# A change to a kernel

A Trainium2 kernel in raw Bass for eight cores. Each change is traced through the code before it is run; then its result is given, and at the end why.

## The inputs

From the reference program:

~~~python
kernel_name = 'mk_prb_d2_jaxref_1024_1e7640'
~~~

The reference program's inputs, by name, type and shape, before any split over the cores:

~~~text
L0_attn_x: float32 [8, 2048, 1024]
L0_attn_W_in: float32 [2048, 1024]
L0_attn_W_state: float32 [128, 1024]
L0_attn_W_dt: float32 [128, 1024]
L0_attn_b_dt: float32 [128]
L0_attn_A_log: float32 [128]
L0_attn_W_C: float32 [1024, 128]
L0_attn_D: float32 [1024]
L0_attn_W_out: float32 [1024, 1024]
L0_ffn_gate_w: float32 [8, 1024]
L0_ffn_w_gate: float32 [4096, 1024]
L0_ffn_w_up: float32 [4096, 1024]
L0_ffn_w_down: float32 [1024, 4096]
L0_ffn_A1: float32 [8, 16, 1024]
L0_ffn_B1: float32 [8, 4096, 16]
L0_ffn_A3: float32 [8, 16, 1024]
L0_ffn_B3: float32 [8, 4096, 16]
L0_ffn_A2: float32 [8, 16, 4096]
L0_ffn_B2: float32 [8, 1024, 16]
L1_attn_log_lambda: float32 [1024]
L1_attn_b_w: float32 [1024, 1024]
L1_attn_b_b: float32 [1024]
L1_attn_c_w: float32 [1024, 1024]
L1_attn_c_b: float32 [1024]
L1_ffn_gate_w: float32 [16, 1024]
L1_ffn_w1: float32 [16, 1024, 512]
L1_ffn_w2: float32 [16, 512, 1024]
L1_ffn_w3: float32 [16, 1024, 512]
L1_ffn_ws1: float32 [1024, 1024]
L1_ffn_ws2: float32 [1024, 1024]
L1_ffn_ws3: float32 [1024, 1024]
~~~

## The kernel

This version passes the check below. Parts that the changes do not touch are left out, as marked.

~~~python
import numpy as np
from contextlib import ExitStack
import concourse.bass as bass
import concourse.mybir as mybir
# ... lines 5 to 10 stand in the diff
AX = mybir.AxisListType
T = 2048
D = 1024
NT = T // 128
NTB = 4
NDC = 8
NFC = 32
E0, E1, R = 8, 16, 16
# ... lines 19 to 24 stand in the diff
    def __init__(self, handle, at):
        self.handle, self.at, self.total = handle, at, 0
    def inc(self, key, by=1):
        self.total += by
        self.at[key] = self.total
        return self.handle, by
    def val(self, key):
        return self.handle, self.at.get(key, 1)
# ... lines 33 to 35 left out
def _prep_weights(ins):
# ... lines 37 to 51 left out
    for k, nm in enumerate(("L0_ffn_w_gate", "L0_ffn_w_up")):
        wg = ins[nm].reshape(32, 128, 8, 128)
        st[:, :, k * 1024:(k + 1) * 1024] = wg.transpose(0, 3, 2, 1).reshape(32, 128, 1024)
    for k, nm in enumerate(("L0_ffn_B1", "L0_ffn_B3")):
# ... lines 56 to 77 left out
    v[:, 26] = 1e-5
# ... lines 79 to 89 stand in the diff
    return {k: np.ascontiguousarray(a, dtype=f) for k, a in w.items()}
_W_SHAPES = {
    "wun": [128, 8192], "wga": [128, 8192], "wsd": [128, 2048], "wc": [128, 1024],
    "wot": [128, 8192], "a13": [128, 2048], "gw0": [128, 64], "gw1": [128, 128],
# ... lines 94 to 100 stand in the diff
    values = {}
    _program(values)
    return _program(values)
def _program(values):
    nc = bass.Bass("TRN2", target_bir_lowering=False)
    x = nc.dram_tensor("x", [T, D], F32, kind="ExternalInput").ap()
    W = {nm: nc.dram_tensor(nm, sh, F32, kind="ExternalInput").ap()
         for nm, sh in _W_SHAPES.items()}
    out = nc.dram_tensor("out", [T, D], F32, kind="ExternalOutput").ap()
# ... lines 110 to 116 stand in the diff
    m_sp = nc.dram_tensor("m_sp", [128, 2048], BF16, kind="Internal").ap()
    w0_sp = nc.dram_tensor("w0_sp", [128, 1024], F32, kind="Internal").ap()
    with ExitStack() as ctx:
        def sem(nm):
            return Count(ctx.enter_context(nc.semaphore(nm)), values.setdefault(nm, {}))
        top = 16512
        O_XNT = top
        O_WD = O_XNT + 32 * KB
        O_R = O_WD + 64 * KB
        O_STR = O_R + 64 * KB
# ... lines 127 to 129 left out
        O_RING = O_W0 + 4 * KB
        O_B2 = O_RING + 7 * KB
        O_XST1 = O_B2 + 2 * KB
        O_XNB1 = O_XST1 + 4 * KB
        O_SMALL = O_XNB1 + 2 * KB
        def at(nm, off, shape, dt=BF16):
            return nc.alloc_sbuf_tensor_at(nm, shape, dt, offset=off)
# ... lines 137 to 181 left out
        MM = [MALL[:, 1024 * k:1024 * k + 1024] for k in range(2)]
# ... lines 183 to 188 left out
        XST = [at("XST0", O_RING, [128, D], F32), at("XST1", O_XST1, [128, D], F32)]
        XNB = [at("XNB0", O_RING + 4 * KB, [128, D]), at("XNB1", O_XNB1, [128, D])]
# ... lines 191 to 208 stand in the diff
        PR = at("PR1", OG + 3 * KB, [128, 4, NT, 16], F32)
        PROD = at("PROD1", OG + 7 * KB, [128, 4, NT, 16], F32)
# ... lines 211 to 213 left out
        OG2 = OG + 11 * KB + 512
# ... lines 215 to 220 left out
        RK = at("RK1", OG2 + 1152, [128, 4, NT], F32)
        STK = at("STK1", OG2 + 1408, [128, 4, NT], F32)
# ... lines 223 to 248 stand in the diff
        VC = {"bdt": 0, "alog": 1, "dcol": 2, "ll": 10, "bb": 18, "eps": 26, "negrate": 27,
              "lam": 28, "oml": 36, "omlbb": 44, "t0": 52, "t1": 53, "rank16": 56, "rank8": 64,
              "rank4": 68}
        def vc(nm, w=1, j=0):
# ... lines 253 to 255 left out
        con_v = sem("constants_by_vector")
# ... lines 257 to 263 stand in the diff
        rs_ready = sem("rstd_step")
# ... lines 265 to 303 left out
        ac_ready = sem("act_ready")
        zm_v = sem("z_mixed")
        xp_in = [sem(f"x1p_tile_in{i}") for i in range(2)]
        dn_full = sem("down_in_psum")
# ... lines 308 to 312 left out
        xt1_full = sem("xn1_transposed_in_psum")
# ... lines 314 to 321 stand in the diff
        h_ready = sem("h_scanned")
        log1_full = sem("logits1_in_psum")
        log1_kept = sem("logits1_kept")
        g1_v = sem("gating1_step_by_vector")
# ... lines 326 to 333 stand in the diff
        ss_ready = sem("shared_silu_ready")
        sa_ready = sem("shared_act_ready")
        ew_in = [sem(f"expert_weights_in{i}") for i in range(NS)]
        xr_in = [sem(f"block_rows_in{i}") for i in range(2)]
        rt_full = sem("block_rows_transposed_in_psum")
        rt_ready = sem("block_rows_transposed")
        e1_full = sem("expert_h1_in_psum")
        e3_full = sem("expert_h3_in_psum")
        es_ready = sem("expert_silu_ready")
        ea_ready = sem("expert_rows_act_ready")
        at_full = sem("expert_act_transposed_in_psum")
# ... lines 345 to 353 stand in the diff
        def U(h, fc, tb2):
            return (h * NFC + fc) * 2 + tb2
        NU = 2 * NFC
        def sync_program(sync):
            sync.dma_start(out=vcon[:, :], in_=W["vcon"]).then_inc(*con_in.inc("vcon", 16))
            sync.dma_start(out=ident[:, :], in_=W["ident"]).then_inc(*con_in.inc("ident", 16))
# ... lines 360 to 368 left out
            for i in range(NT):
# ... lines 370 to 372 left out
                if i + 4 < NT:
                    sync.wait_ge(*xp_out[i % 4].val(i))
                    sync.dma_start(out=XS[i % 4][:, :], in_=x[(i + 4) * 128:(i + 5) * 128, :]
# ... lines 376 to 388 stand in the diff
                    sync.dma_start(out=XST[t % 2][:, :], in_=x1p[i * 128:(i + 1) * 128, :]
                                   ).then_inc(*xp_in[t % 2].inc(i, 16))
                if h == 1:
                    sync.wait_ge(*x1_out[1].val(7))
                    sync.wait_ge(*xn1_ready.val(7))
                    sync.wait_ge(*xn_out[1].val(7))
                load_x1p(1)
                sync.wait_ge(*ac_ready.val(U(h, NFC - 1, 1)))
                sync.wait_ge(*zz_full.val((U(h, NFC - 1, 1), 1)))
                sync.wait_ge(*zm_v.val((h, 1, 5)))
                load_x1p(0)
                if h == 0:
# ... lines 401 to 408 stand in the diff
                    sync.dma_start(out=x1d[i * 128:(i + 1) * 128, :], in_=XST[t % 2][:, :]
                                   ).then_inc(*x1_out[t % 2].inc(i, 16))
                    sync.wait_ge(*xn1_ready.val(i))
                    sync.dma_start(out=xnd[i * 128:(i + 1) * 128, :], in_=XNB[t % 2][:, :]
                                   ).then_inc(*xn_out[t % 2].inc(i, 16))
                    if t + 2 < 8:
                        sync.wait_ge(*x1_out[t % 2].val(i))
                        load_x1p(t + 2)
                if h == 0:
# ... lines 418 to 457 stand in the diff
                               ).then_inc(*p_out[i % 2].inc(i, 16))
                sync.wait_ge(*p_out[i % 2].val(i))
# ... lines 460 to 470 stand in the diff
                               in_=W["wd"][:, fc * 1024:(fc + 2) * 1024]).then_inc(*wd_in.inc(0, 16))
        def cast_expert(pool, n):
            e, (nm, off) = n // 3, (("w1", 0), ("w3", 4096), ("w2", 8192))[n % 3]
            pool.dma_start(out=wcat[e * 128:(e + 1) * 128, off:off + 4096], in_=W[nm][e]
                           ).then_inc(*wcat_out.inc(0, 16))
        def load_expert(pool, s, j):
            b = s * SL + j
            pool.indirect_dma_start(out=EW[s][:, :], out_offset=None, in_=wcat,
# ... lines 479 to 488 stand in the diff
# ... lines 489 to 491 left out
            pool.dma_start(out=WC[:, :], in_=W["wc"]).then_inc(*w_in["wc"].inc(0, 16))
# ... lines 493 to 511 left out
            for h in range(2):
                for fc in range(NFC):
                    n = h * NFC + fc
                    if n >= 3:
                        p = n - 3
                        pool.wait_ge(*zz_full.val((U(p // NFC, p % NFC, 1), 1)))
# ... lines 518 to 521 left out
                        if h == 0 and fc == 7:
                            for i in range(4):
# ... lines 524 to 572 stand in the diff
# ... lines 573 to 659 left out
            for n, (ec, tb) in enumerate(XB_ORDER):
                act.wait_ge(*xb_full.val(n))
# ... lines 662 to 666 left out
# ... lines 667 to 692 stand in the diff
                    act.activation(ES[p % 2][:, :], PS[1 + p % 2][:, :], AF.Silu).then_inc(*es_ready.inc(p))
# ... lines 694 to 705 stand in the diff
            if n >= 3:
                act.wait_ge(*a_ready.val(n - 3))
            if n == 4 * NFC:
                act.wait_ge(*x1_out[0].val(6))
                act.wait_ge(*xn_out[0].val(6))
            act.activation(SR[n % 3][:, :], PS[i % 2][:, :], AF.Silu).then_inc(*s_ready.inc(n))
        def ln1_scalar(act, i):
# ... lines 713 to 720 left out
# ... lines 721 to 728 stand in the diff
        def tensor_program(pe):
# ... lines 730 to 741 left out
            def fold():
                pe.wait_ge(*w_in["wsd"].val(0))
                pe.wait_ge(*w_in["wun"].val(0))
                for k in range(4):
                    for q in range(2):
                        dc = 2 * k + q
# ... lines 748 to 999 left out
        def layer1(pe):
# ... lines 1001 to 1009 left out
# ... lines 1010 to 1029 stand in the diff
                    m = pe.matmul(PS[ic % 2][:, :], lhsT=WS1[:, dc, ic * 128:(ic + 1) * 128],
                                  rhs=XNT[:, dc, tb * 512:(tb + 1) * 512], start=dc == 0, stop=dc == 7)
                m.then_inc(*s1_full.inc((tb, ic)))
# ... lines 1033 to 1039 stand in the diff
            def rows_transposed(p):
                pe.wait_ge(*xr_in[p % 2].val(p))
# ... lines 1042 to 1048 stand in the diff
                m.then_inc(*rt_full.inc(p))
            def first(p, lo, bank, full):
                w = EW[p % NS]
                for dc in range(8):
                    m = pe.matmul(PS[bank][:, :], lhsT=XRT[p % 2][:, dc, :],
# ... lines 1054 to 1062 stand in the diff
                        pe.wait_ge(*es_ready.val(p - 2))
                    first(p, 0, 1 + p % 2, e1_full)
                if p > 0:
                    pe.wait_ge(*ea_ready.val(p - 1))
                    if p >= 2:
                        pe.wait_ge(*at_ready.val(p - 2))
                    for ic in range(4):
# ... lines 1070 to 1103 stand in the diff
            vec.wait_ge(*con_in.val("ident"))
# ... lines 1105 to 1108 left out
            vec.tensor_tensor(vc("t1"), vc("t1"), vc("t0"), OP.add).then_inc(*con_v.inc("softplus"))
# ... lines 1110 to 1303 left out
        def down_vector(vec, h):
# ... lines 1305 to 1321 left out
            for t in range(8):
# ... lines 1323 to 1325 left out
                for dh in range(2):
                    n = 2 * i + dh
                    cols = slice(dh * 512, dh * 512 + 512)
# ... lines 1329 to 1349 left out
        def layer1_vector(vec):
            vec.wait_ge(*log1_full.val(15))
            vec.tensor_copy(SC[:, 0:8, :], LG1[:, :, :]).then_inc(*log1_kept.inc("h0"))
# ... lines 1353 to 1386 stand in the diff
                                   OP.mult, OP.add).then_inc(*h_ready.inc(ec))
        def top4(vec):
            def step(nm, instr):
                instr.then_inc(*g1_v.inc(nm))
                vec.wait_ge(*g1_v.val(nm))
# ... lines 1392 to 1423 left out
                step(("X", k), vec.scalar_tensor_tensor(CU[:, :, :], PR[:, k, :, :], -4.0, CU[:, :, :],
                                                        OP.mult, OP.add))
            step("sel", vec.tensor_scalar(SELB[:, :, :], CU[:, :, :], 0.0, None, OP.is_lt))
        def places(vec):
            def step(nm, instr):
                instr.then_inc(*g1_v.inc(nm))
# ... lines 1430 to 1436 stand in the diff
                                           first_rows.unsqueeze(1).broadcast_to([128, 16, 16]), OP.is_gt))
            step("blocks", vec.tensor_reduce(NBK[:, :], NBT[:, :, :], AX.X, OP.add))
            step("ends", vec.tensor_tensor_scan(END[:, :], one.broadcast_to([128, 16]), NBK[:, :], 0.0,
                                                OP.mult, OP.add))
            step("starts", vec.tensor_tensor(STA[:, :], END[:, :], NBK[:, :], OP.subtract))
            ranks = PS[5][:, 0:256].rearrange("p (t e) -> p t e", t=NT, e=16)
            step("rk0", vec.tensor_tensor(PROD[:, :, :, :], PR[:, :, :, :], of_slot(ranks), OP.mult))
            step("rk1", vec.tensor_reduce(RK[:, :, :], PROD[:, :, :, :], AX.X, OP.add))
            step("st0", vec.tensor_tensor(PROD[:, :, :, :], PR[:, :, :, :],
                                          STA[:, :].unsqueeze(1).unsqueeze(1).broadcast_to([128, 4, NT, 16]),
# ... lines 1447 to 1452 stand in the diff
            same = NEQ[:, :, :].rearrange("p s j -> p (s j)")
            step("eb0", vec.tensor_tensor(EBT[:, :, :], END[:, :].unsqueeze(1).broadcast_to([128, NB, 16]),
                                          block.unsqueeze(2).broadcast_to([128, NB, 16]), OP.is_le))
            step("eb", vec.tensor_reduce(flat, EBT[:, :, :], AX.X, OP.add))
            step("first", vec.memset(NEQ[:, :, 0:1], 0.0))
            step("same", vec.tensor_tensor(NEQ[:, :, 1:SL], EB[:, :, 1:SL], EB[:, :, 0:SL - 1], OP.is_equal))
            step("row", vec.tensor_scalar(flat, flat, 128.0, part, OP.mult, OP.add))
            step("wix", vec.scalar_tensor_tensor(WIX[:, :], same, float(NOT_IN), flat, OP.mult, OP.add))
        def shared_vector(vec, tb):
            if tb == 0:
                vec.wait_ge(*xb_full.val(31))
                vec.wait_ge(*h_ready.val(7))
            for ic in range(8):
# ... lines 1466 to 1472 stand in the diff
            x_ = XT[i % 2]
            for dh in range(2):
# ... lines 1475 to 1489 stand in the diff
            block.sync(sync_program)
            block.scalar(scalar_program)
# ... lines 1492 to 1507 left out
~~~

## The check

Each version is built for the chip and then run in the instruction-level simulator with its race detector on. The run must end, and the outputs must be finite and agree with the reference within bounds. A version can fail by a data race, a semaphore race, a deadlock, NaN or inf, wrong values, a read of memory that it has not written, or a refusal by the build. The simulator fills memory that was never written with NaN and refuses most reads of bytes that still belong to an earlier tile.

## Change 1, to the kernel above

~~~diff
--- before.py
+++ after.py
@@ -5,6 +5,7 @@
 from concourse.bass_utils import run_bass_kernel_spmd
 F32 = mybir.dt.float32
 BF16 = mybir.dt.bfloat16
+F16 = mybir.dt.float16
 U32 = mybir.dt.uint32
 AF = mybir.ActivationFunctionType
 OP = mybir.AluOpType
@@ -19,6 +20,7 @@
 KB = 1024
 NS, SL = 4, 20
 NB = NS * SL
+NP = NB - 1
 NOT_IN = 8192
 DT_TOP = float(np.log(np.expm1(10.0)))
 class Count:
@@ -79,11 +81,12 @@
     v[:, 56:72] = np.arange(16, 0, -1)
     w["vcon"] = v
     w["ident"] = np.eye(128, dtype=f)
-    g = np.zeros((128, 128), f)
+    g = np.zeros((128, 192), f)
     g[:, 0:16] = 128 * np.arange(16)
-    g[:, 16:96] = np.arange(80)
-    g[:, 96] = np.arange(128)
-    g[:, 97] = 1
+    g[:, 16] = np.arange(128)
+    g[:, 17] = 1
+    g[:, 32:48] = 128 * np.arange(16)[None, :] + np.arange(128)[:, None]
+    g[:, 64:192] = np.arange(128)
     w["gcon"] = g
     w["tri"] = np.triu(np.ones((128, 128), f), 1)
     w["ones"] = np.ones((128, 128), f)
@@ -94,7 +97,7 @@
     "st": [32, 128, 2432], "wd": [128, 32768], "b2": [128, 1024],
     "bw": [128, 8192], "cw": [128, 8192], "ws1": [128, 8192], "ws3": [128, 8192],
     "ws2": [128, 8192], "w1": [16, 128, 4096], "w3": [16, 128, 4096],
-    "w2": [16, 128, 4096], "cb": [1, 1024], "gcon": [128, 128], "tri": [128, 128],
+    "w2": [16, 128, 4096], "cb": [1, 1024], "gcon": [128, 192], "tri": [128, 128],
     "ones": [128, 128], "vcon": [128, 80], "ident": [128, 128],
 }
 def build():
@@ -110,7 +113,6 @@
     x1p = nc.dram_tensor("x1p", [T, D], F32, kind="Internal").ap()
     x1d = nc.dram_tensor("x1d", [T, D], F32, kind="Internal").ap()
     xnd = nc.dram_tensor("xnd", [T, D], BF16, kind="Internal").ap()
-    xsd = nc.dram_tensor("xsd", [NB * 128, D], BF16, kind="Internal").ap()
     ysd = nc.dram_tensor("ysd", [NB * 128, D], F32, kind="Internal").ap()
     wcat = nc.dram_tensor("wcat", [E1 * 128, 12288], BF16, kind="Internal").ap()
     xa_sp = nc.dram_tensor("xa_sp", [128, 4096], BF16, kind="Internal").ap()
@@ -191,18 +193,14 @@
         BW = at("BW", O_STR, [128, 8, 1024])
         V = [at(f"V{i}", O_R + 8 * KB * i, [128, T], F32) for i in range(4)]
         H1 = at("H1", O_R + 32 * KB, [128, 8, T])
-        WS1 = at("WS1", O_WD, [128, 8, 1024])
-        WS3 = at("WS3", O_WD + 16 * KB, [128, 8, 1024])
-        XN1 = at("XN1", O_WD + 32 * KB, [128, NT, D])
-        SHA = [at(f"SHA{i}", (O_STR + 8 * KB * i) if i < 2 else (O_R + 8 * KB * i), [128, 8, 512])
-               for i in range(4)]
-        SS = [at(f"SS{i}", O_RING + KB * i, [128, 512]) for i in range(3)]
+        WS1 = at("WS1", O_STR + 22 * KB, [128, 8, 1024])
+        WS3 = at("WS3", O_WD + 48 * KB, [128, 8, 1024])
+        SHA = [at(f"SHA{i}", o, [128, 8, 512]) for i, o in enumerate(
+            (O_STR, O_XNT + 48 * KB, O_XNT + 72 * KB, O_XNT + 96 * KB))]
         LG1 = at("LG1", O_SMALL + 1472, [128, 8, 16], F32)
-        ZERO = at("ZERO", O_XNB1, [128, D])
-        GC = at("GC", O_RING + 6 * KB, [128, 128], F32)
-        TRI = at("TRI", O_RING + 6 * KB + 512, [128, 128])
-        ONE = at("ONE", O_RING + 6 * KB + 768, [128, 128])
-        OG = O_STR + 16 * KB
+        R1 = at("R1", O_WD, [128, 4, NT, 128], F16)
+        B1 = at("B1", O_WD + 16 * KB, [128, 4, NT, NB], F16)
+        OG = O_WD + 26 * KB
         SC = at("SC1", OG, [128, NT, 16], F32)
         CU = at("CU1", OG + KB, [128, NT, 16], F32)
         E1Q = at("EQ1", OG + 2 * KB, [128, NT, 16], F32)
@@ -223,26 +221,36 @@
         NBK = at("NBK1", OG2 + 1664, [128, 16], F32)
         END = at("END1", OG2 + 1728, [128, 16], F32)
         STA = at("STA1", OG2 + 1792, [128, 16], F32)
+        QQ = at("QQ1", OG2 + 1856, [128, 4, NT], F32)
+        RR = at("RR1", OG2 + 2112, [128, 4, NT], F32)
+        BL = at("BL1", OG2 + 2368, [128, 4, NT], F32)
         EB = at("EB1", OG2, [128, NS, SL], F32)
         NEQ = at("NEQ1", OG2 + 320, [128, NS, SL], F32)
+        OC = O_WD + 41 * KB
+        GC = at("GC", OC, [128, 192], F32)
+        TRI = at("TRI", OC + KB, [128, 128])
+        ONE = at("ONE", OC + KB + 256, [128, 128])
+        SS = [at(f"SS{i}", OC + (2 + i) * KB, [128, 512]) for i in range(3)]
         CK = at("CK1", O_SMALL + 1472, [128, 4, NT], F32)
         POS = at("POS1", O_SMALL + 1728, [128, 4, NT], U32)
         WIX = at("WIX1", O_SMALL + 2272, [128, NB], U32)
-        OS = (O_WD + 32 * KB, O_WD + 56 * KB, O_XNT + 40 * KB, O_XNT)
-        EW = [at(f"EW{i}", o, [128, 12288]) for i, o in enumerate(OS)]
-        OB = O_STR + 16 * KB
+        IDX = at("IDX1", O_XNB1 + 1280, [128, NB], U32)
+        EW = [at(f"EW{i}", O_WD + 24 * KB * i, [128, 12288]) for i in range(NS)]
+        OB = O_STR + 8 * KB
         XR = [at(f"XR{i}", OB + 2 * KB * i, [128, D]) for i in range(2)]
         XRT = [at(f"XRT{i}", OB + (4 + 2 * i) * KB, [128, 8, 128]) for i in range(2)]
         ES = [at(f"ES{i}", OB + (8 + i) * KB, [128, 512]) for i in range(2)]
         EA = [at(f"EA{i}", OB + (10 + i) * KB, [128, 512]) for i in range(2)]
         EAT = [at(f"EAT{i}", OB + (12 + i) * KB, [128, 4, 128]) for i in range(2)]
-        YB = [at(f"YB{i}", OB + (14 + 4 * i) * KB, [128, D], F32) for i in range(2)]
-        CB = at("CB", OB + 22 * KB, [128, D], F32)
-        CW = at("CW", O_XNT + 24 * KB, [128, 8, 1024])
-        WS2 = at("WS2", O_WD + 32 * KB, [128, 8, 1024])
-        XT = [at(f"XT{i}", O_WD + (48 + 4 * i) * KB, [128, D], F32) for i in range(2)]
-        YG = [at(f"YG{i}", (O_WD + (56 + 4 * i) * KB) if i < 6 else (O_XNT + (40 + 4 * (i - 6)) * KB),
-                 [128, D], F32) for i in range(12)]
+        YB = [at(f"YB{i}", O_STR + (38 + 2 * i) * KB, [128, 512], F32) for i in range(3)]
+        WS3B = at("WS3B", O_WD, [128, 8, 1024])
+        CW = at("CW", O_WD + 24 * KB, [128, 8, 1024])
+        WS2 = at("WS2", O_WD + 48 * KB, [128, 8, 1024])
+        NYG = 7
+        YG = [at(f"YG{i}", (O_WD + (72 + 4 * i) * KB) if i < 6 else OB, [128, D], F32) for i in range(NYG)]
+        XT = [at(f"XT{i}", OB + (4 + 4 * i) * KB, [128, D], F32) for i in range(2)]
+        CB = at("CB", O_STR + 38 * KB, [128, D], F32)
+        S2R = [at(f"SP{i}", O_STR + (42 + i) * KB, [128, 512]) for i in range(3)]
         PS = [ctx.enter_context(nc.psum_tensor(f"PS{i}", [128, 512], F32)) for i in range(8)]
         def pb(i):
             return PS[i][:, :].bitcast(BF16)
@@ -257,7 +265,7 @@
         idb_ready = sem("identity_cast")
         w_in = {nm: sem("in_" + nm) for nm in
                 ("gw0", "gw1", "wun", "wsd", "wga", "wc", "wot", "a13", "b2", "bw", "cw",
-                 "ws1", "ws3", "ws2", "tri", "ones")}
+                 "ws1", "ws3", "ws3b", "ws2", "tri", "ones")}
         wd_in = sem("in_wd")
         xs_in = [sem(f"x_tile_in{i}") for i in range(8)]
         x_stats = sem("x_stats")
@@ -314,8 +322,6 @@
         xnt1_ready = sem("xnt1_ready")
         x1_out = [sem(f"x1_stored{i}") for i in range(2)]
         xn_out = [sem(f"xn1_stored{i}") for i in range(2)]
-        zero_ready = sem("zeros_ready")
-        zeros_out = sem("rows_zeroed")
         wcat_out = sem("expert_weights_cast")
         xb_full = sem("xb_in_psum")
         v_ready = sem("v_ready")
@@ -326,8 +332,8 @@
         g1_s = sem("gating1_step_by_scalar")
         gcon_in = sem("routing_constants_in")
         rank_full = sem("ranks_in_psum")
-        xn1_in = sem("xn1_rows_in")
-        rows_out = sem("rows_scattered")
+        b1_ready = sem("blocks_one_hot")
+        inv_full = sem("tokens_of_rows_in_psum")
         cb_in = sem("c_b_in")
         s1_full = sem("shared_h1_in_psum")
         s3_full = sem("shared_h3_in_psum")
@@ -345,9 +351,9 @@
         at_ready = sem("expert_act_transposed")
         ey_full = sem("expert_out_in_psum")
         ey_ready = sem("expert_out_kept")
-        y_out = [sem(f"expert_out_stored{i}") for i in range(2)]
+        y_out = [sem(f"expert_out_stored{i}") for i in range(3)]
         xt_in = [sem(f"x1_tile_in{i}") for i in range(2)]
-        yg_in = [sem(f"expert_rows_in{i}") for i in range(12)]
+        yg_in = [sem(f"expert_rows_in{i}") for i in range(NYG)]
         p_full = sem("layer1_out_in_psum")
         p_v = sem("layer1_out_step")
         p_out = [sem(f"out_stored{i}") for i in range(2)]
@@ -376,13 +382,6 @@
                                    ).then_inc(*xs_in[i % 4].inc(("again", i + 4), 16))
             for i in range(4):
                 sync.wait_ge(*xp_out[i].val(12 + i))
-            sync.wait_ge(*zero_ready.val(0))
-            flat = xsd.rearrange("(p r) d -> p (r d)", p=128)
-            for c in range(10):
-                sync.dma_start(out=flat[:, c * 8192:(c + 1) * 8192].rearrange("p (r d) -> p r d", r=8, d=D),
-                               in_=ZERO[:, :].unsqueeze(1).broadcast_to([128, 8, D])
-                               ).then_inc(*zeros_out.inc(0, 16))
-            sync.wait_ge(*zeros_out.val(0))
             for h in range(2):
                 def load_x1p(t):
                     i = 8 * h + t
@@ -401,8 +400,6 @@
                     sync.wait_ge(*spill.val(("xa",)))
                     sync.dma_start(out=XAALL[:, :], in_=xa_sp).then_inc(*xa_in.inc(0, 16))
                     sync.dma_start(out=W0B[:, :], in_=w0_sp).then_inc(*w0_in.inc(0, 16))
-                else:
-                    sync.dma_start(out=GC[:, :], in_=W["gcon"]).then_inc(*gcon_in.inc(0, 16))
                 for t in range(8):
                     i = 8 * h + t
                     sync.wait_ge(*x1_ready.val(2 * i + 1))
@@ -418,40 +415,25 @@
                     sync.wait_ge(*dn_full.val(15))
                     sync.dma_start(out=MALL[:, :], in_=m_sp).then_inc(*m_in.inc(0, 16))
             sync.wait_ge(*dn_full.val(31))
-            sync.wait_ge(*xn_out[0].val(14))
-            sync.wait_ge(*xn_out[1].val(15))
-            for i in range(NT):
-                sync.dma_start(out=XN1[:, i, :], in_=xnd[i * 128:(i + 1) * 128, :]
-                               ).then_inc(*xn1_in.inc(0, 16))
-            sync.wait_ge(*rows_out.val(0))
-            sync.wait_ge(*g1_v.val("c"))
-            sync.wait_ge(*g1_v.val("wix"))
-            sync.wait_ge(*x1_out[0].val(14))
-            sync.wait_ge(*x1_out[1].val(15))
-            sync.wait_ge(*sa_ready.val(31))
-            sync.dma_start(out=CB[:, :], in_=W["cb"].broadcast_to([128, D])).then_inc(*cb_in.inc(0, 16))
-            def load_rows(p):
+            sync.dma_start(out=GC[:, :], in_=W["gcon"]).then_inc(*gcon_in.inc(0, 16))
+            for i in range(2):
+                sync.wait_ge(*x1_out[i].val(14 + i))
+                sync.wait_ge(*xn_out[i].val(14 + i))
+            for p in range(NP):
                 b = (p % NS) * SL + p // NS
-                sync.dma_start(out=XR[p % 2][:, :], in_=xsd[b * 128:(b + 1) * 128, :]
-                               ).then_inc(*xr_in[p % 2].inc(p, 16))
-            def store_rows(p):
-                b = (p % NS) * SL + p // NS
-                sync.wait_ge(*ey_ready.val((p, 1)))
-                sync.dma_start(out=ysd[b * 128:(b + 1) * 128, :], in_=YB[p % 2][:, :]
-                               ).then_inc(*y_out[p % 2].inc(p, 16))
-            load_rows(0)
-            load_rows(1)
-            for p in range(NB):
-                if p + 2 < NB:
-                    sync.wait_ge(*rt_full.val(p))
-                    load_rows(p + 2)
-                if p > 0:
-                    store_rows(p - 1)
-            store_rows(NB - 1)
-            sync.wait_ge(*ey_full.val((NB - 4, 1)))
+                for dh in range(2):
+                    n = 2 * p + dh
+                    sync.wait_ge(*ey_ready.val(n))
+                    sync.dma_start(out=ysd[b * 128:(b + 1) * 128, dh * 512:(dh + 1) * 512], in_=YB[n % 3][:, :]
+                                   ).then_inc(*y_out[n % 3].inc(n, 16))
+            sync.wait_ge(*ea_ready.val(NP - 1))
+            sync.wait_ge(*at_ready.val(NP - 1))
             for i in range(2):
                 sync.dma_start(out=XT[i][:, :], in_=x1d[i * 128:(i + 1) * 128, :]
                                ).then_inc(*xt_in[i].inc(i, 16))
+            for n in range(2 * NP - 3, 2 * NP):
+                sync.wait_ge(*y_out[n % 3].val(n))
+            sync.dma_start(out=CB[:, :], in_=W["cb"].broadcast_to([128, D])).then_inc(*cb_in.inc(0, 16))
             for i in range(NT):
                 sync.wait_ge(*p_v.val((i, "y3")))
                 sync.dma_start(out=out[i * 128:(i + 1) * 128, :], in_=XT[i % 2][:, :]
@@ -460,11 +442,11 @@
                 if i + 2 < NT:
                     sync.dma_start(out=XT[i % 2][:, :], in_=x1d[(i + 2) * 128:(i + 3) * 128, :]
                                    ).then_inc(*xt_in[i % 2].inc(i + 2, 16))
-        def load_w(pool, nm, dst, n, by):
+        def load_w(pool, nm, dst, n, by, signal=None):
             flat = dst[:, :, :].rearrange("p a b -> p (a b)")
             for c in range(0, n, by):
                 pool.dma_start(out=flat[:, c:c + by], in_=W[nm][:, c:c + by]
-                               ).then_inc(*w_in[nm].inc(0, 16))
+                               ).then_inc(*w_in[signal or nm].inc(0, 16))
         def load_wd(pool, lo, hi):
             for fc in range(lo, hi, 2):
                 pool.dma_start(out=WD[:, fc:fc + 2, :].rearrange("p a b -> p (a b)"),
@@ -479,10 +461,10 @@
                                     in_offset=bass.IndirectOffsetOnAxis(ap=WIX[:, b:b + 1], axis=0),
                                     bounds_check=last_row[0], oob_is_err=False
                                     ).then_inc(*ew_in[s].inc(j, 16))
+        CAST_AT = list(range(14, NFC, 3)) + list(range(NFC + 4, 2 * NFC, 3))
         last_row = []
         def gpsimd_program(pool):
             last_row.append(pool.to_reg(E1 * 128 - 1))
-            pool.memset(ZERO[:, :], 0.0).then_inc(*zero_ready.inc(0))
             pool.wait_ge(*xs_in[3].val(3))
             load_w(pool, "wsd", WSD, 2048, 2048)
             load_w(pool, "wun", WUN, 8192, 2048)
@@ -524,49 +506,79 @@
                                 pool.wait_ge(*xp_out[i].val(12 + i))
                         if h == 0 and 7 <= fc < 11:
                             load_wd(pool, 24 + 2 * (fc - 7), 26 + 2 * (fc - 7))
-                        if 12 <= n < 60:
-                            cast_expert(pool, n - 12)
+                        if n in CAST_AT:
+                            cast_expert(pool, CAST_AT.index(n))
+                        if n == NFC + 2:
+                            for t in range(8):
+                                pool.wait_ge(*dn_full.val(2 * t + 1))
+                                cast_expert(pool, len(CAST_AT) + 2 * t)
+                                cast_expert(pool, len(CAST_AT) + 2 * t + 1)
             pool.wait_ge(*zz_full.val((U(1, NFC - 1, 1), 1)))
             load_w(pool, "bw", BW, 8192, 2048)
-            pool.wait_ge(*ac_ready.val(U(1, NFC - 1, 1)))
+            done = len(CAST_AT) + 16
+            for n in range(done, 48):
+                pool.wait_ge(*dn_full.val(17 + 2 * ((n - done) // 2)))
+                cast_expert(pool, n)
+            pool.wait_ge(*dn_full.val(31))
             pool.dma_start(out=TRI[:, :], in_=W["tri"]).then_inc(*w_in["tri"].inc(0, 16))
             pool.dma_start(out=ONE[:, :], in_=W["ones"]).then_inc(*w_in["ones"].inc(0, 16))
-            pool.wait_ge(*dn_full.val(31))
+            pool.wait_ge(*x1_out[0].val(14))
+            pool.wait_ge(*xn_out[0].val(14))
             load_w(pool, "ws1", WS1, 8192, 2048)
             load_w(pool, "ws3", WS3, 8192, 2048)
-            pool.wait_ge(*xn1_in.val(0))
-            pool.wait_ge(*zeros_out.val(0))
-            pool.wait_ge(*g1_v.val("pos"))
-            for k in range(4):
-                for i in range(NT):
-                    pool.indirect_dma_start(out=xsd, out_offset=bass.IndirectOffsetOnAxis(
-                        ap=POS[:, k, i:i + 1], axis=0), in_=XN1[:, i, :], in_offset=None
-                    ).then_inc(*rows_out.inc(0, 16))
+            pool.wait_ge(*g1_v.val("blk"))
+            pool.tensor_tensor(B1[:, :, :, :], GC[:, 64:64 + NB].unsqueeze(1).unsqueeze(1).broadcast_to([128, 4, NT, NB]),
+                               BL[:, :, :].unsqueeze(3).broadcast_to([128, 4, NT, NB]), OP.is_equal
+                               ).then_inc(*b1_ready.inc(0))
+            pool.wait_ge(*b1_ready.val(0))
+            pool.tensor_tensor(B1[:, :, :, :], B1[:, :, :, :],
+                               GC[:, 32:48].unsqueeze(1).unsqueeze(3).broadcast_to([128, 4, NT, NB]), OP.mult
+                               ).then_inc(*b1_ready.inc(1))
+            def load_rows(p):
+                b = (p % NS) * SL + p // NS
+                pool.indirect_dma_start(out=XR[p % 2][:, :], out_offset=None, in_=xnd,
+                                        in_offset=bass.IndirectOffsetOnAxis(ap=IDX[:, b:b + 1], axis=0)
+                                        ).then_inc(*xr_in[p % 2].inc(p, 16))
             pool.wait_ge(*g1_v.val("wix"))
             pool.wait_ge(*wcat_out.val(0))
-            pool.wait_ge(*rows_out.val(0))
+            pool.wait_ge(*inv_full.val(0))
+            pool.wait_ge(*g1_v.val("idx"))
+            pool.wait_ge(*xb_full.val(31))
+            for i in range(2):
+                pool.wait_ge(*xn_out[i].val(14 + i))
+                load_rows(i)
             load_expert(pool, 0, 0)
+            pool.wait_ge(*sa_ready.val(7))
+            pool.wait_ge(*ss_ready.val(7))
+            load_expert(pool, 1, 0)
             pool.wait_ge(*h_ready.val(7))
-            load_expert(pool, 1, 0)
-            pool.wait_ge(*s3_full.val((3, 7)))
+            pool.wait_ge(*s3_full.val((0, 7)))
             load_expert(pool, 2, 0)
             load_expert(pool, 3, 0)
-            load_w(pool, "cw", CW, 8192, 2048)
-            for p in range(NS, NB):
-                pool.wait_ge(*ey_full.val((p - NS, 1)))
-                load_expert(pool, p % NS, p // NS)
-            pool.wait_ge(*ey_full.val((NB - 4, 1)))
-            load_w(pool, "ws2", WS2, 8192, 2048)
-            for i in range(2):
-                pool.wait_ge(*y_out[i].val(NB - 2 + i))
+            for p in range(NP):
+                if p + 2 < NP:
+                    pool.wait_ge(*rt_full.val(p))
+                    load_rows(p + 2)
+                if 1 <= p and p + 3 < NP:
+                    pool.wait_ge(*ey_full.val(2 * (p - 1) + 1))
+                    load_expert(pool, (p + 3) % NS, (p + 3) // NS)
+            for s, nm, dst in ((3, "", None), (0, "ws3", WS3B), (1, "cw", CW), (2, "ws2", WS2)):
+                if dst is not None:
+                    last = max(p for p in range(NP) if p % NS == s)
+                    pool.wait_ge(*ey_full.val(2 * last + 1))
+                    load_w(pool, nm, dst, 8192, 2048, "ws3b" if nm == "ws3" else nm)
+            for n in range(2 * NP - 3, 2 * NP):
+                pool.wait_ge(*y_out[n % 3].val(n))
+            pool.wait_ge(*ey_full.val(2 * NP - 1))
+            pool.wait_ge(*rt_full.val(NP - 1))
             for i in range(NT):
                 for k in range(4):
                     n = 4 * i + k
-                    if n >= 12:
-                        pool.wait_ge(*p_v.val(((n - 12) // 4, f"y{(n - 12) % 4}")))
-                    pool.indirect_dma_start(out=YG[n % 12][:, :], out_offset=None, in_=ysd,
+                    if n >= NYG:
+                        pool.wait_ge(*p_v.val(((n - NYG) // 4, f"y{(n - NYG) % 4}")))
+                    pool.indirect_dma_start(out=YG[n % NYG][:, :], out_offset=None, in_=ysd,
                                             in_offset=bass.IndirectOffsetOnAxis(ap=POS[:, k, i:i + 1], axis=0)
-                                            ).then_inc(*yg_in[n % 12].inc(n, 16))
+                                            ).then_inc(*yg_in[n % NYG].inc(n, 16))
         def scalar_program(act):
             act.wait_ge(*con_in.val("ident"))
             act.activation(vc("t0"), vc("alog"), AF.Abs).then_inc(*con_s.inc("abs"))
@@ -667,26 +679,33 @@
                 if n == 3:
                     act.wait_ge(*g1_v.val("shift"))
                     act.activation(SC[:, :, :], SC[:, :, :], AF.Exp).then_inc(*g1_s.inc("exp"))
-            for n in range(32):
-                act.wait_ge(*s1_full.val((n // 8, n % 8)))
-                if n >= 3:
-                    act.wait_ge(*sa_ready.val(n - 3))
-                elif n == 0:
-                    act.wait_ge(*x1_out[0].val(14))
-                    act.wait_ge(*xn_out[0].val(14))
-                act.activation(SS[n % 3][:, :], PS[n % 2][:, :], AF.Silu).then_inc(*ss_ready.inc(n))
-            act.wait_ge(*rows_out.val(0))
-            act.wait_ge(*g1_v.val("c"))
-            act.wait_ge(*g1_v.val("wix"))
+            def shared_silu(tb):
+                ring = SS if tb == 0 else S2R
+                for ic in range(8):
+                    n = 8 * tb + ic
+                    act.wait_ge(*s1_full.val((tb, ic)))
+                    if n >= 3:
+                        act.wait_ge(*sa_ready.val(n - 3))
+                    elif n == 0:
+                        act.wait_ge(*dn_full.val(31))
+                    if n == 8:
+                        act.wait_ge(*y_out[(2 * NP - 1) % 3].val(2 * NP - 1))
+                        act.wait_ge(*y_out[(2 * NP - 2) % 3].val(2 * NP - 2))
+                        act.wait_ge(*xr_in[(NP - 1) % 2].val(NP - 1))
+                        act.wait_ge(*xr_in[(NP - 2) % 2].val(NP - 2))
+                    act.activation(ring[n % 3][:, :], PS[n % 2][:, :], AF.Silu).then_inc(*ss_ready.inc(n))
+            shared_silu(0)
             def rows_transposed(p):
                 act.wait_ge(*rt_full.val(p))
                 if p >= 2:
                     act.wait_ge(*e3_full.val(p - 2))
+                else:
+                    act.wait_ge(*xb_full.val(31))
                 act.copy(XRT[p % 2][:, :, :], pb(0).rearrange("p (c t) -> p c t", c=8, t=128)
                          ).then_inc(*rt_ready.inc(p))
             rows_transposed(0)
-            for p in range(NB + 1):
-                if p < NB:
+            for p in range(NP + 1):
+                if p < NP:
                     act.wait_ge(*e1_full.val(p))
                     if p >= 2:
                         act.wait_ge(*ea_ready.val(p - 2))
@@ -694,12 +713,14 @@
                 if p > 0:
                     act.wait_ge(*at_full.val(p - 1))
                     if p >= 3:
-                        act.wait_ge(*ey_full.val((p - 3, 1)))
+                        act.wait_ge(*ey_full.val(2 * (p - 3) + 1))
                     act.copy(EAT[(p - 1) % 2][:, :, :],
                              pb(5)[:, 0:512].rearrange("p (c t) -> p c t", c=4, t=128)
                              ).then_inc(*at_ready.inc(p - 1))
-                if p + 1 < NB:
+                if p + 1 < NP:
                     rows_transposed(p + 1)
+            for tb in range(1, NTB):
+                shared_silu(tb)
         def silu_unit(act, i, k):
             n = 2 * i + k
             act.wait_ge(*(d1_full if k else c1_full).val(i))
@@ -721,8 +742,6 @@
             if i % 8 >= 2:
                 act.wait_ge(*xt1_full.val(i - 2))
                 act.wait_ge(*xn_out[p].val(i - 2))
-            elif i == 1:
-                act.wait_ge(*zeros_out.val(0))
             act.activation(XNB[p][:, :], XST[p][:, :], AF.Identity, bias=NM1[:, p:p + 1],
                            scale=RS1[:, p:p + 1]).then_inc(*xn1_ready.inc(i))
         XB_ORDER = [(0, 0), (0, 1), (0, 2), (0, 3)] + [(ec, tb) for ec in range(1, 8) for tb in range(4)]
@@ -1010,20 +1029,36 @@
             ranks(pe)
             for n in range(16, 32):
                 xb(pe, n)
+            pe.wait_ge(*g1_v.val("r1"))
+            pe.wait_ge(*b1_ready.val(1))
+            for k in range(4):
+                for i in range(NT):
+                    m = pe.matmul(PS[7][:, 0:NB], lhsT=R1[:, k, i, :], rhs=B1[:, k, i, :],
+                                  start=k + i == 0, stop=k == 3 and i == NT - 1)
+            m.then_inc(*inv_full.inc(0))
             pe.wait_ge(*w_in["ws1"].val(0))
             pe.wait_ge(*w_in["ws3"].val(0))
             for n in range(27, 32):
                 pe.wait_ge(*v_ready.val(XB_ORDER[n]))
-            for tb in range(NTB):
-                shared(pe, tb)
+            shared(pe, 0, WS3)
             experts(pe)
+            pe.wait_ge(*w_in["ws3b"].val(0))
+            shared(pe, 1, WS3B)
             pe.wait_ge(*w_in["cw"].val(0))
             pe.wait_ge(*w_in["ws2"].val(0))
-            for n in range(32):
-                out1(pe, n)
-        def shared(pe, tb):
+            for tb in range(NTB):
+                pe.wait_ge(*sa_ready.val(8 * tb + 7))
+                for n in range(8 * tb, 8 * tb + 8):
+                    out1(pe, n)
+                if tb + 2 < NTB:
+                    shared(pe, tb + 2, WS3B)
+        def shared(pe, tb, w3):
             for ic in range(8):
                 n = 8 * tb + ic
+                if n == 8:
+                    pe.wait_ge(*rt_ready.val(NP - 1))
+                    pe.wait_ge(*es_ready.val(NP - 1))
+                    pe.wait_ge(*ea_ready.val(NP - 1))
                 if n >= 2:
                     pe.wait_ge(*ss_ready.val(n - 2))
                 for dc in range(8):
@@ -1033,7 +1068,7 @@
                 if n >= 2:
                     pe.wait_ge(*sa_ready.val(n - 2))
                 for dc in range(8):
-                    m = pe.matmul(PS[2 + ic % 2][:, :], lhsT=WS3[:, dc, ic * 128:(ic + 1) * 128],
+                    m = pe.matmul(PS[2 + ic % 2][:, :], lhsT=w3[:, dc, ic * 128:(ic + 1) * 128],
                                   rhs=XNT[:, dc, tb * 512:(tb + 1) * 512], start=dc == 0, stop=dc == 7)
                 m.then_inc(*s3_full.inc((tb, ic)))
         def experts(pe):
@@ -1042,7 +1077,7 @@
                 if p >= 1:
                     pe.wait_ge(*rt_ready.val(p - 1))
                 else:
-                    pe.wait_ge(*ss_ready.val(31))
+                    pe.wait_ge(*ss_ready.val(7))
                 for dc in range(8):
                     m = pe.transpose(pb(0)[:, dc * 128:(dc + 1) * 128], XR[p % 2][:, dc * 128:(dc + 1) * 128],
                                      identb[:, :])
@@ -1054,9 +1089,9 @@
                                   rhs=w[:, lo + dc * 512:lo + (dc + 1) * 512], start=dc == 0, stop=dc == 7)
                 m.then_inc(*full.inc(p))
             rows_transposed(0)
-            pe.wait_ge(*sa_ready.val(31))
-            for p in range(NB + 1):
-                if p < NB:
+            pe.wait_ge(*sa_ready.val(7))
+            for p in range(NP + 1):
+                if p < NP:
                     pe.wait_ge(*ew_in[p % NS].val(p // NS))
                     pe.wait_ge(*rt_ready.val(p))
                     if p >= 2:
@@ -1070,34 +1105,35 @@
                         m = pe.transpose(pb(5)[:, ic * 128:(ic + 1) * 128],
                                          EA[(p - 1) % 2][:, ic * 128:(ic + 1) * 128], identb[:, :])
                     m.then_inc(*at_full.inc(p - 1))
-                if p < NB:
+                if p + 1 < NP:
+                    rows_transposed(p + 1)
+                if p < NP:
                     if p >= 2:
                         pe.wait_ge(*ea_ready.val(p - 2))
                     first(p, 4096, 3 + p % 2, e3_full)
                 if p > 0:
                     pe.wait_ge(*at_ready.val(p - 1))
                     for dh in range(2):
+                        n = 2 * (p - 1) + dh
                         if p >= 2:
-                            pe.wait_ge(*ey_ready.val((p - 2, dh)))
+                            pe.wait_ge(*ey_ready.val(n - 2))
                         for ic in range(4):
                             lo = 8192 + ic * 1024 + dh * 512
                             m = pe.matmul(PS[6 + dh][:, :], lhsT=EAT[(p - 1) % 2][:, ic, :],
                                           rhs=EW[(p - 1) % NS][:, lo:lo + 512], start=ic == 0, stop=ic == 3)
-                        m.then_inc(*ey_full.inc((p - 1, dh)))
-                if p + 1 < NB:
-                    rows_transposed(p + 1)
+                        m.then_inc(*ey_full.inc(n))
         def out1(pe, n):
             i, dh = n // 2, n % 2
             if n >= 4:
                 pe.wait_ge(*p_v.val(((n - 4) // 2, f"p{n % 2}")))
             else:
-                pe.wait_ge(*rt_ready.val(NB - 1))
-                pe.wait_ge(*ea_ready.val(NB - 1))
+                pe.wait_ge(*at_ready.val(NP - 1))
+                pe.wait_ge(*ey_ready.val(2 * NP - 1))
             for ec in range(8):
-                pe.matmul(PS[n % 4][:, :], lhsT=H1[:, ec, i * 128:(i + 1) * 128],
+                pe.matmul(PS[4 + n % 4][:, :], lhsT=H1[:, ec, i * 128:(i + 1) * 128],
                           rhs=CW[:, ec, dh * 512:(dh + 1) * 512], start=ec == 0, stop=False)
             for ic in range(8):
-                m = pe.matmul(PS[n % 4][:, :], lhsT=SHA[i // 4][:, ic, (i % 4) * 128:(i % 4 + 1) * 128],
+                m = pe.matmul(PS[4 + n % 4][:, :], lhsT=SHA[i // 4][:, ic, (i % 4) * 128:(i % 4 + 1) * 128],
                               rhs=WS2[:, ic, dh * 512:(dh + 1) * 512], start=False, stop=ic == 7)
             m.then_inc(*p_full.inc(n))
         def vector_program(vec):
@@ -1353,34 +1389,39 @@
             vec.tensor_copy(SC[:, 8:16, :], PS[5][:, 0:128].rearrange("p (a b) -> p a b", a=8, b=16)
                             ).then_inc(*log1_kept.inc(1))
             top4(vec)
-            for ec in range(4):
+            scan1(vec, 0)
+            scan1(vec, 1)
+            places(vec)
+            for ec in range(2, 6):
                 scan1(vec, ec)
-            places(vec)
-            for ec in range(4, 8):
+            vec.wait_ge(*inv_full.val(0))
+            vec.wait_ge(*xn_out[1].val(15))
+            vec.tensor_copy(IDX[:, :], PS[7][:, 0:NB]).then_inc(*g1_v.inc("idx"))
+            for ec in range(6, 8):
                 scan1(vec, ec)
-            for tb in range(NTB):
-                shared_vector(vec, tb)
-            for p in range(NB + 1):
-                if p < NB:
+            shared_vector(vec, 0)
+            for p in range(NP + 1):
+                if p < NP:
                     vec.wait_ge(*es_ready.val(p))
                     vec.wait_ge(*e3_full.val(p))
                     if p >= 2:
                         vec.wait_ge(*at_full.val(p - 2))
-                    elif p == 0:
-                        vec.wait_ge(*rows_out.val(0))
                     vec.tensor_tensor(EA[p % 2][:, :], PS[3 + p % 2][:, :], ES[p % 2][:, :], OP.mult
                                       ).then_inc(*ea_ready.inc(p))
                 if p > 0:
-                    q = p - 1
-                    if q >= 2:
-                        vec.wait_ge(*y_out[q % 2].val(q - 2))
                     for dh in range(2):
-                        vec.wait_ge(*ey_full.val((q, dh)))
-                        vec.tensor_copy(YB[q % 2][:, dh * 512:(dh + 1) * 512], PS[6 + dh][:, :]
-                                        ).then_inc(*ey_ready.inc((q, dh)))
+                        n = 2 * (p - 1) + dh
+                        if n >= 3:
+                            vec.wait_ge(*y_out[n % 3].val(n - 3))
+                        vec.wait_ge(*ey_full.val(n))
+                        vec.tensor_copy(YB[n % 3][:, :], PS[6 + dh][:, :]).then_inc(*ey_ready.inc(n))
+            shared_vector(vec, 1)
             vec.wait_ge(*cb_in.val(0))
-            for i in range(NT):
-                out1_vector(vec, i)
+            for tb in range(NTB):
+                for i in range(4 * tb, 4 * tb + 4):
+                    out1_vector(vec, i)
+                if tb + 2 < NTB:
+                    shared_vector(vec, tb + 2)
         def scan1(vec, ec):
             vec.wait_ge(*v_ready.val((ec, 3)))
             vec.tensor_tensor_scan(H1[:, ec, :], vc("lam", 1, ec).broadcast_to([128, T]), V[ec % 4][:, :], 0.0,
@@ -1430,7 +1471,7 @@
                 vec.wait_ge(*g1_v.val(nm))
             def of_slot(a):
                 return a.unsqueeze(1).broadcast_to([128, 4, NT, 16])
-            first_rows, block, part, one = GC[:, 0:16], GC[:, 16:96], GC[:, 96:97], GC[:, 97:98]
+            first_rows, block, part, one = GC[:, 0:16], GC[:, 64:64 + NB], GC[:, 16:17], GC[:, 17:18]
             vec.wait_ge(*gcon_in.val(0))
             vec.wait_ge(*rank_full.val(0))
             step("full", vec.tensor_tensor(NBT[:, :, :], PS[6][:, 0:16].unsqueeze(2).broadcast_to([128, 16, 16]),
@@ -1447,6 +1488,16 @@
                                           OP.mult))
             step("st1", vec.tensor_reduce(STK[:, :, :], PROD[:, :, :, :], AX.X, OP.add))
             step("pos", vec.scalar_tensor_tensor(POS[:, :, :], STK[:, :, :], 128.0, RK[:, :, :], OP.mult, OP.add))
+            over = PROD[:, :, :, 0:15]
+            step("over", vec.tensor_tensor(over, RK[:, :, :].unsqueeze(3).broadcast_to([128, 4, NT, 15]),
+                                           GC[:, 1:16].unsqueeze(1).unsqueeze(1).broadcast_to([128, 4, NT, 15]),
+                                           OP.is_ge))
+            step("q", vec.tensor_reduce(QQ[:, :, :], over, AX.X, OP.add))
+            step("blk", vec.tensor_tensor(BL[:, :, :], STK[:, :, :], QQ[:, :, :], OP.add))
+            step("rr", vec.scalar_tensor_tensor(RR[:, :, :], QQ[:, :, :], -128.0, RK[:, :, :], OP.mult, OP.add))
+            vec.tensor_tensor(R1[:, :, :, :], GC[:, 64:192].unsqueeze(1).unsqueeze(1).broadcast_to([128, 4, NT, 128]),
+                              RR[:, :, :].unsqueeze(3).broadcast_to([128, 4, NT, 128]), OP.is_equal
+                              ).then_inc(*g1_v.inc("r1"))
             step("c0", vec.tensor_tensor(PROD[:, :, :, :], PR[:, :, :, :], of_slot(SC[:, :, :]), OP.mult))
             step("c", vec.tensor_reduce(CK[:, :, :], PROD[:, :, :, :], AX.X, OP.add))
             flat = EB[:, :, :].rearrange("p s j -> p (s j)")
@@ -1466,7 +1517,7 @@
                 n = 8 * tb + ic
                 vec.wait_ge(*ss_ready.val(n))
                 vec.wait_ge(*s3_full.val((tb, ic)))
-                vec.tensor_tensor(SHA[tb][:, ic, :], PS[2 + ic % 2][:, :], SS[n % 3][:, :], OP.mult
+                vec.tensor_tensor(SHA[tb][:, ic, :], PS[2 + ic % 2][:, :], (SS if tb == 0 else S2R)[n % 3][:, :], OP.mult
                                   ).then_inc(*sa_ready.inc(n))
         def out1_vector(vec, i):
             vec.wait_ge(*xt_in[i % 2].val(i))
@@ -1475,15 +1526,15 @@
                 n = 2 * i + dh
                 cols = slice(dh * 512, dh * 512 + 512)
                 vec.wait_ge(*p_full.val(n))
-                vec.tensor_tensor(x_[:, cols], PS[n % 4][:, :], x_[:, cols], OP.add
+                vec.tensor_tensor(x_[:, cols], PS[4 + n % 4][:, :], x_[:, cols], OP.add
                                   ).then_inc(*p_v.inc((i, f"p{dh}")))
             vec.wait_ge(*p_v.val((i, "p1")))
             vec.tensor_tensor(x_[:, :], x_[:, :], CB[:, :], OP.add).then_inc(*p_v.inc((i, "cb")))
             vec.wait_ge(*p_v.val((i, "cb")))
             for k in range(4):
                 n = 4 * i + k
-                vec.wait_ge(*yg_in[n % 12].val(n))
-                vec.scalar_tensor_tensor(x_[:, :], YG[n % 12][:, :], CK[:, k, i:i + 1], x_[:, :], OP.mult, OP.add
+                vec.wait_ge(*yg_in[n % NYG].val(n))
+                vec.scalar_tensor_tensor(x_[:, :], YG[n % NYG][:, :], CK[:, k, i:i + 1], x_[:, :], OP.mult, OP.add
                                          ).then_inc(*p_v.inc((i, f"y{k}")))
                 vec.wait_ge(*p_v.val((i, f"y{k}")))
         with nc.Block() as block:
~~~

### Trace

1. Inventory of the hunks.
   - F16 and NP = 79 are new. `gcon` becomes 192 wide, and `xsd` is gone.
   - Layout: WS1, WS3, SHA, R1, B1, the OG scratch, GC/TRI/ONE/SS, IDX, the four EW, the OB ring, three half-row YB, WS3B, CW, WS2, seven YG, XT, CB and S2R move or appear.
   - Semaphores: `ws3b`, `b1_ready`, `inv_full` and a third `y_out` are added. `zero_ready`, `zeros_out`, `xn1_in` and `rows_out` go.
   - sync: zeroing and row loads go; the stores become half-row ones, XT and CB remain.
   - pool: casts are respread, B1 is built, and xnd rows are gathered through IDX.
   - scalar: `shared_silu(0)` runs before the experts, tb 1 to 3 after, in S2R.
   - PE: inverse matmuls go into PS[7], `out1` moves to banks 4 to 7, shared is split around the experts.
   - vector: `places` gains q, blk, rr, r1; IDX is copied; YB rotates by n % 3.

2. Are the routing numbers right? 8192 assignments over 16 experts need at most 64 + 15 = 79 blocks, so NP = 79 suffices. p = 0 gives block 0, p = 78 gives 2·20 + 19 = 59, and only block 79 (p = 79) is omitted. `over` compares RK with 128..1920, so q = RK // 128, blk = STK + q, rr = RK − 128q. R1 is 0/1, and B1 holds token ids up to 2047, integers fp16 represents exactly. Each row has at most one contributor, so the sum is exact; unused rows read token 0. All rows of blocks 0..78 are stored, so POS finds written data.

3. Does the O_WD scratch fit? R1 takes 16384 bytes and B1 10240, ending at O_WD+26 KB, which is OG. OG2 is O_WD+37.5 KB, and BL ends at 38400 + 2624 = 41024, below OC at 41984. SS ends at O_WD+46 KB, below WS3 at 48 KB. The printed scratch does not collide; EBT's address is not printed.

4. Expert loads over that scratch: EW0 covers R1 and the first 8 KB of B1, and pool waits `inv_full.val(0)`. EW1 (24..48 KB) covers gating data, GC and SS: `sa_ready.val(7)` puts the vector past `places`, and `ss_ready.val(7)` covers the SS writes. EW2 and EW3 cover WS3 and V: `h_ready.val(7)` and `s3_full.val((0, 7))` close them.

5. Could `places` deadlock with the inverse? Vector scans 0 and 1, runs `places`, then scans 2..5 before waiting for `inv_full`. PE completes xb 16..31 before the inverse; with four V buffers, filling ec = 7 needs only h 3, which the vector has produced by then. Pool builds B1 after `blk`, before PE needs it. No cycle appears. IDX is copied from PS[7] before any ey matmul writes that bank, because `ew_in[0]` comes after pool's `g1_v.val("idx")`.

6. Legality of the pool's work: both `tensor_tensor` calls touch only SBUF, so the Trainium skill's ban on GpSimd in PSUM is not met. The second reads B1 after `b1_ready.val(0)`.

7. After the experts: SHA1 is O_WD+16..24, SHA2 40..48, SHA3 64..72; WS3B is 0..16, CW 24..40, WS2 48..64, YG0..5 72..96. These are disjoint, and each reload waits for the last ey of its EW slot (p = 76, 77, 78). PE order shared 1, out 0, shared 2, out 1, shared 3 matches the vector's order. XT0 lies on XRT and XT1 on ES/EA; `ea_ready.val(NP - 1)` and `at_ready.val(NP - 1)` cover those reads.

8. YB against S2R. `YB` starts at `O_STR + (38 + 2 * i) * KB`, with 2 KB each: YB0 38..40, YB1 40..42, YB2 42..44. `S2R` starts at `O_STR + (42 + i) * KB`: SP0 42..43, SP1 43..44, SP2 44..45. SP0 and SP1 therefore lie on YB2. Its last user is n with n % 3 == 2. With 2·NP = 158, the last three stores are n = 155 (YB2), 156 (YB0), 157 (YB1).

9. What does the scalar engine wait for before writing SP0? At n == 8 it waits `y_out[(2 * NP - 1) % 3].val(2 * NP - 1)`, i.e. y_out[1] for 157, and the (2·NP − 2) line, y_out[0] for 156. y_out[2] for 155 is not named. n = 8 writes SP2; n = 9 writes `ring[0]`, which is SP0, over bytes the store of 155 reads from SBUF.

10. Does another chain order it? Vector waits `y_out[n % 3].val(n - 3)`; n = 157 reaches only 154, so vector never waits for 155. PE's shared 1 needs `ws3b`, whose load pool issues after ey_full 153 and before pool's own `y_out` loop. CB waits for all three, but on sync, and the vector takes `cb_in` only after `shared_vector(vec, 1)`. For n = 9 the scalar's s1_full, and for n = 10 to 15 sa_ready, bring no 155. No semaphore path is left.

11. Does queue order replace the wait? sync issues 155, 156, 157 in order, but the Trainium skill's DMA page says completion is not FIFO per issuing engine, and names the completion semaphore as the author's ordering. The same page says a semaphore's strongly ordered write follows earlier writes of that SDMA engine; with equal 128-partition shapes, 157 probably lands after 155 on the chip. A detector that orders DMA accesses through their own semaphores would still see SP0's write against 155's read as unordered.

12. Is there a similar gap at YB's start? Vector's first copies n = 0, 1, 2 wait for no `y_out`. The waits removed from sync ahead of the old CB included `x1_out[1].val(15)`. O_XST1 is O_W0+13 KB; O_W0 is not printed. If XST1 lies near O_STR+39..43 KB, as IDX at O_XNB1+1280 just clear of YB2 suggests, the YB copies overwrite the source of the x1d store of tile 15. Vector waits only `xn_out[1].val(15)`; pool waits `x1_out[0].val(14)` and both xn_out; sync's own `x1_out` waits gate the ysd stores, and only the copies from n = 3 on inherit them. This would be a second gap of the same kind, met earlier, but its address rests on an unprinted line.

13. Weighing: routing, scratch and the late layout hold. The deciding fault is in printed offsets: SP0 and SP1 on YB2 with the waits naming YB0 and YB1. The XST1 gap, if the offset is as inferred, would be reported first, in the same class. Values would most likely remain right, since the stores are short and far ahead. The forecast is a data race report; the remaining chance of a pass rests on the detector treating same-queue stores as ordered.

Verdict before the run: it fails with a data race (chance of passing: 17 in 100).

### Result

The version was refused by the build.

~~~text
AssertionError: tensor_tensor on nc.gpsimd: is_equal with in0 dt.float32, in1 dt.float32 and out dt.float16 has no Pool-engine datapath: with a floating-point out the Pool engine runs only pow, or add, subtract and mult on floating-point inputs (neuron-cc: NCC_IBIR766 "the Pool engine only supports pow/add/subtract/mult for float TensorTensor", or NCC_IXCG966 / NCC_IXCG083 when in0 is a 32- or 64-bit integer); use nc.vector.tensor_tensor
  line 1550, in kernel: nc = build()
  line 105, in build: _program(values)
  line 1545, in _program: block.gpsimd(gpsimd_program)
  line 530, in gpsimd_program: pool.tensor_tensor(B1[:, :, :, :], GC[:, 64:64 + NB].unsqueeze(1).unsqueeze(1).broadcast_to([128, 4, NT, NB]),
~~~

## Trying a fix

The build refuses pool's first `tensor_tensor` into B1: `is_equal` with fp32 inputs GC and BL and an fp16 output has no Pool datapath. The change set this off by adding B1 on gpsimd; step 6 checked only memory and ordering, not the operation. The second call is `mult` on floating-point inputs, which the message lists as allowed, and no other pool `tensor_tensor` is printed. A repair can form the 0/1 array on an engine that compares. The vector engine already holds GC and produces BL, and its R1 uses the same fp32-to-fp16 comparison. The comparison belongs after `blk`, counted in `g1_v`; pool waits for that count and keeps the multiply.

~~~diff
--- before.py
+++ after.py
@@ -527,9 +527,5 @@
             load_w(pool, "ws1", WS1, 8192, 2048)
             load_w(pool, "ws3", WS3, 8192, 2048)
-            pool.wait_ge(*g1_v.val("blk"))
-            pool.tensor_tensor(B1[:, :, :, :], GC[:, 64:64 + NB].unsqueeze(1).unsqueeze(1).broadcast_to([128, 4, NT, NB]),
-                               BL[:, :, :].unsqueeze(3).broadcast_to([128, 4, NT, NB]), OP.is_equal
-                               ).then_inc(*b1_ready.inc(0))
-            pool.wait_ge(*b1_ready.val(0))
+            pool.wait_ge(*g1_v.val("b1"))
             pool.tensor_tensor(B1[:, :, :, :], B1[:, :, :, :],
                                GC[:, 32:48].unsqueeze(1).unsqueeze(3).broadcast_to([128, 4, NT, NB]), OP.mult
@@ -1495,4 +1491,7 @@
             step("q", vec.tensor_reduce(QQ[:, :, :], over, AX.X, OP.add))
             step("blk", vec.tensor_tensor(BL[:, :, :], STK[:, :, :], QQ[:, :, :], OP.add))
+            step("b1", vec.tensor_tensor(B1[:, :, :, :],
+                                         GC[:, 64:64 + NB].unsqueeze(1).unsqueeze(1).broadcast_to([128, 4, NT, NB]),
+                                         BL[:, :, :].unsqueeze(3).broadcast_to([128, 4, NT, NB]), OP.is_equal))
             step("rr", vec.scalar_tensor_tensor(RR[:, :, :], QQ[:, :, :], -128.0, RK[:, :, :], OP.mult, OP.add))
             vec.tensor_tensor(R1[:, :, :, :], GC[:, 64:192].unsqueeze(1).unsqueeze(1).broadcast_to([128, 4, NT, 128]),
~~~

Pool is left with only a floating-point multiply, and its wait for `b1` orders the vector's write before it. `b1_ready.val(1)` becomes count 1 and still gates the matmuls; no new cycle or space appears. The tail stores of steps 8 to 12 look covered: on one ring a later store's semaphore write follows the earlier store's read. The remaining risk is a fault in this large rewrite that the refusal hid, so a pass is likelier than not. Chance of passing: 72 in 100.

The patched version failed with a data race.

~~~text
RaceCondition: Single-core race (core 0)
WRITE(WS1_125) without proper synchronization with prior op READ(XNB0_117) which is PE instruction #5129, but this WRITE is only synchronized with PE instructions through #5128. The current op is SDMA packets on SWDGE queue 0 (qPoolDynamic) engines 0,1,2,3,4,5,6,7,8,9,10,11,12,13,14,15 (#158 on engine 0).
Prior Instruction I-13145 :  PE Matmult out=[dt.bfloat16@PS6_set:[[1024, 128], [1, 128]]] in=[dt.bfloat16@identb_s_45_set:[[128, 128], [1, 128]], dt.bfloat16@XNB0_117_set:[[1024, 128], [1, 128]]] start_tensor_calc=True stop_tensor_calc=True is_transpose=True tile_size=(128, 128) tile_position=(0, 0) 
[cut]
~~~

### A second try, on top of the first

The refusal is gone, and the build and part of the run succeed; a race it hid now shows. Pool DMA #158 writes WS1 while PE transpose #5129 may still read XNB0; the pool is synchronized only through PE #5128. The message is cut after the prior instruction. The change moved WS1 from O_WD to O_STR + 22 KB, and XNB0, at O_RING + 4 KB, likely lies inside its 16 KB. Before `load_w` of ws1 the pool waits for `dn_full` 31 and both stores of tile 14. The stores free XST0 and XNB0 from sync; the PE also transposes XNB0 for tile 14, likely after its last down matmul. The repair can wait for the transposes' own count. Scalar already uses `xt1_full.val(i - 2)` before rewriting XNB. The IDX write over XNB1 is covered by `inv_full`, which the PE signals later.

~~~diff
--- before.py
+++ after.py
@@ -525,4 +525,5 @@
             pool.wait_ge(*x1_out[0].val(14))
             pool.wait_ge(*xn_out[0].val(14))
+            pool.wait_ge(*xt1_full.val(14))
             load_w(pool, "ws1", WS1, 8192, 2048)
             load_w(pool, "ws3", WS3, 8192, 2048)
~~~

`xt1_full.val(14)` follows the last even tile's transposes, so the WS1 load starts after every PE read of XNB0. The transposes wait for nothing this load supplies, so no cycle should arise, and no space or count changes. XST1 under YB and YB2 under SP0 and SP1 rest on ring order, which covers a read ahead of a later write. Another reader hidden in the unprinted ring lines is the main risk; a pass is somewhat more likely. Chance of passing: 66 in 100.

The patched version passed the check.

The patched version passed the simulator check; it was not run on a chip. Together the patches cure both faults. They give up the Pool compare and any overlap of the `WS1` load with tile 14's transposes. The wait could equally stand directly before the `ws1` load's `x1_out` wait. That `XNB0` lies inside `WS1` and when the PE transposes tile 14 were inferred from left-out lines.

## Why change 1 failed

The deciding rule is the message's own, not a skill page's: in a `tensor_tensor` with a floating-point output the Pool engine runs only pow, or add, subtract and mult on floating-point inputs. The kernel before the change gave Pool no printed `tensor_tensor`.

The refusal hid a second fault. A write to a buffer placed over old bytes has to be ordered after every engine's earlier accesses to them, and a DMA's completion count does not by itself cover another engine's reads. `dn_full.val(31)` covers PE work only up to the matmul that raises it, and the transposes of tile 14 come later. Before the change `WS1` lay at `O_WD`, over bytes of `WD`, where the same count served.

In the patched version the vector's compare, Pool's multiply and the PE's matmuls keep that order.

On a chip. The build refuses this version, so no program exists and nothing reaches a chip.

The trace in hindsight. Step 6 went wrong. It closed "both `tensor_tensor` calls touch only SBUF" after checking memory and order, and never asked whether Pool runs `OP.is_equal` on float operands. The operation and the three dtypes are printed; with the rule in the message they decide the case.

Steps 8 to 11 rested the forecast on SP0 and SP1 over YB2. Neither try touched those lines, and the patched version passed. Within one ring a later packet's write comes after an earlier packet's read. The stores of 155 and 157 have equal shapes and are issued from one queue, so the full count of `y_out[1].val(157)` covers the reads of 155. Step 10's "No semaphore path is left" is therefore false, and so is step 13's naming of this overlap as the deciding fault. Step 11 came close to this, but step 13 left it only the remaining chance of a pass.

Step 12's XST1 gap needs an unprinted address. Those lines also stayed as they were, and the check drew no report. The store of tile 15's x1d rows is issued before its xnd store, so by the same rule `xn_out[1].val(15)` covers its reads if both use the same rings.

The race that did exist was in no step. Step 1 listed WS1 as moved, but no step asked which earlier PE reads its load has to follow.

To carry over. When a change adds a Pool `tensor_tensor`, check its operation and all three dtypes, not only that the operands lie in SBUF: the message refuses `is_equal` on floats with a float output. When a change moves a buffer, list every engine that may still read or write the bytes under its new place.
